# A change to a kernel

A Trainium2 kernel in raw Bass. Each change is traced through the code before it is run; then its result is given, and at the end why.

## The inputs

From the reference program:

~~~python
kernel_name = 'mk_macaron_d1_jaxref_r8_33ad34'
_drawn_inputs = setup_inputs
def setup_inputs(seed: int=0):
    np.random.seed(seed)
    _w = jnp.asarray
    def _L0_attn_setup():
        import jax, jax.numpy as jnp
        import numpy as np
        D_MODEL = 256
        NUM_HEADS = 16
        HEAD_DIM = D_MODEL // NUM_HEADS
        SCALE = HEAD_DIM ** (-0.5)
        ALPHA = 1.0
        key = jax.random.key(seed)
        ks = jax.random.split(key, 9)
        B, T = (2, 256)
        s = 0.02
        w = lambda k: jax.random.normal(k, (D_MODEL, D_MODEL), jnp.float32) * s
        b = lambda k: jax.random.normal(k, (D_MODEL,), jnp.float32) * s
        return {'x': jax.random.normal(ks[0], (B, T, D_MODEL), jnp.float32), 'q_w': w(ks[1]), 'q_b': b(ks[2]), 'k_w': w(ks[3]), 'k_b': b(ks[4]), 'v_w': w(ks[5]), 'v_b': b(ks[6]), 'o_w': w(ks[7]), 'o_b': b(ks[8])}
    _L0_attn_in = _L0_attn_setup()
    def _L0_ffn_setup():
        import jax, jax.numpy as jnp
        import numpy as np
        TOPK = 2
        NORM_TOPK = True
        SCALE = 1.0
        EPS = 1e-09
        key = jax.random.key(seed)
        ks = jax.random.split(key, 9)
        h, i, E = (256, 128, 16)
        std = 0.02
        return {'x': jax.random.normal(ks[0], (1, 256, h), jnp.float32), 'Wr': jax.random.normal(ks[1], (E, h), jnp.float32) * std, 'bias': jnp.zeros((E,), jnp.float32), 'Wg': jax.random.normal(ks[2], (E, h, i), jnp.float32) * std, 'Wu': jax.random.normal(ks[3], (E, h, i), jnp.float32) * std, 'Wd': jax.random.normal(ks[4], (E, i, h), jnp.float32) * std, 'sWg': jax.random.normal(ks[5], (h, i), jnp.float32) * std, 'sWu': jax.random.normal(ks[6], (h, i), jnp.float32) * std, 'sWd': jax.random.normal(ks[7], (i, h), jnp.float32) * std}
    _L0_ffn_in = _L0_ffn_setup()
    _d = {'L0_attn_x': _L0_attn_in['x'], 'L0_attn_q_w': _L0_attn_in['q_w'], 'L0_attn_q_b': _L0_attn_in['q_b'], 'L0_attn_k_w': _L0_attn_in['k_w'], 'L0_attn_k_b': _L0_attn_in['k_b'], 'L0_attn_v_w': _L0_attn_in['v_w'], 'L0_attn_v_b': _L0_attn_in['v_b'], 'L0_attn_o_w': _L0_attn_in['o_w'], 'L0_attn_o_b': _L0_attn_in['o_b'], 'L0_ffn_Wr': _L0_ffn_in['Wr'], 'L0_ffn_bias': _L0_ffn_in['bias'], 'L0_ffn_Wg': _L0_ffn_in['Wg'], 'L0_ffn_Wu': _L0_ffn_in['Wu'], 'L0_ffn_Wd': _L0_ffn_in['Wd'], 'L0_ffn_sWg': _L0_ffn_in['sWg'], 'L0_ffn_sWu': _L0_ffn_in['sWu'], 'L0_ffn_sWd': _L0_ffn_in['sWd']}
    _x0 = _d['L0_attn_x']
    _d['L0_attn_x'] = jax.random.normal(jax.random.fold_in(jax.random.key(seed), 1), (2, 512, 256), dtype=_x0.dtype)
    del _x0
    return _d
def setup_inputs(seed=0):
    import zlib
    import numpy as np
    out = dict(_drawn_inputs(seed))
    spreads = {'L0_ffn_bias': (0.0, 0.8)}
    factors = {'L0_attn_q_w': 8.0,
     'L0_attn_q_b': 64.0,
     'L0_attn_k_w': 8.0,
     'L0_attn_k_b': 22.548,
     'L0_attn_v_b': 8.0,
     'L0_attn_o_b': 2.954,
     'L0_ffn_Wr': 7.39,
     'L0_ffn_Wg': 6.784,
     'L0_ffn_Wu': 6.694,
     'L0_ffn_Wd': 6.69,
     'L0_ffn_sWg': 4.845,
     'L0_ffn_sWu': 4.753,
     'L0_ffn_sWd': 4.769}
    for name, (base, spread) in spreads.items():
        noise = np.random.default_rng([zlib.crc32(name.encode()), seed]).standard_normal(out[name].shape)
        drawn = base * np.exp(spread * noise) if base else spread * noise
        out[name] = jnp.asarray(drawn.astype(out[name].dtype))
    for name, factor in factors.items():
        out[name] = (out[name] * factor).astype(out[name].dtype)
    return out
~~~

## The kernel

This version passes the check below. Parts that the changes do not touch are left out, as marked.

~~~python
from contextlib import ExitStack
import concourse.bass as bass
from concourse import mybir
ALU = mybir.AluOpType
ACT = mybir.ActivationFunctionType
AX = mybir.AxisListType
F32 = mybir.dt.float32
F32R = mybir.dt.float32r
BF16 = mybir.dt.bfloat16
F16 = mybir.dt.float16
I32 = mybir.dt.int32
U32 = mybir.dt.uint32
P = 128
NEG = -3.0e38
def macaron_kernel(nc, x, q_w, k_w, v_w, o_w, qk_b, v_b, o_b, r_w, r_b, experts, masks, out):
    B, SEQ, D = x.shape
    E = experts.shape[0] - 1
    F = experts.shape[2] // 6
    N = B * SEQ
    NT = N // P
    KT = D // P
    NP_ = NT // 2
    H, HD = 16, 16
    QT = SEQ // P
    NB = (2 * N + E * (P - 1)) // P
# ... lines 26 to 29 left out
    EPS_LN, EPS_TOP = 1e-5, 1e-9
    WE = KT * 2 * F + D
    GU = 2 * F
    XW = D + 1
    NOWHERE = 1 << 29
    STK = 6 * HD
    STM = STK + 2
    STD = STM + 3
    VW = HD + 1
    assert (P, KT, F, NB, QT) == (128, 2, 128, 31, 4)
    x_v = x.rearrange("b (t p) d -> p (b t) d", p=P)
    out_v = out.rearrange("b (t p) d -> p (b t) d", p=P)
    slots_x = nc.dram_tensor("slots_x", (NB * P, XW), F32, kind="Internal").ap()
    results = nc.dram_tensor("results", (2 * 2 * N, D), F32, kind="Internal").ap()
    parts_d = nc.dram_tensor("parts_d", (2, KT, B, 3, P, SEQ), BF16, kind="Internal").ap()
    with ExitStack() as ctx:
        def sb(name, shape, dt=F32, to=ctx):
            return to.enter_context(nc.sbuf_tensor(name, shape, dt))
        def sem(name):
            return ctx.enter_context(nc.semaphore(name))
        bank = [ctx.enter_context(nc.psum_tensor(f"bank{i}", [P, 512], F32)) for i in range(8)]
        wh = sb("wh", [P, E + 1, WE], F32R)
        r0 = ExitStack()
        w_raw = sb("w_raw", [P, E + 1, WE], F32, r0)
        r0.close()
        wl = sb("wl", [P, E + 1, WE], F32R)
        rw = [sb(f"rw_{i}", [P, KT, E], F32R) for i in "hl"]
        rw_s = sb("rw_s", [P, KT, E])
        res = sb("res", [P, NT, D])
# ... lines 59 to 63 left out
        ones_b = sb("ones_b", [P, P], BF16)
        below_b = sb("below_b", [P, P], BF16)
# ... lines 66 to 76 left out
        qkb = sb("qkb", [P, 2, KT])
        vb = sb("vb", [P, D])
        ob = sb("ob", [P, D])
        rb = sb("rb", [P, E])
        dn = sb("dn", [P, E])
        kk = sb("kk", [P, NT])
        lt = sb("lt", [P, E, E], BF16)
        bno = sb("bno", [1, NB])
        mx = sb("mx", [P, NT])
        rsum = sb("rsum", [P, NT])
        top = sb("top", [P, 2, NT])
        fst = sb("fst", [P, NT])
        gate = sb("gate", [P, 2, NT])
        nblk = sb("nblk", [P, E])
        base = sb("base", [P, E])
        incl = sb("incl", [1, E])
        bex = sb("bex", [1, NB])
        bexi = sb("bexi", [1, NB + 1], I32)
        slot = sb("slot", [P, 2, NT], U32)
        r1 = ExitStack()
        xnT = [sb(f"xnT_{i}", [P, KT, N], F32R, r1) for i in "hl"]
        r1.close()
        r1 = ExitStack()
        sb("below_wa", [P, 2 * KT * N], F32, r1)
        r0 = ExitStack()
        wa_raw = [sb(f"wa_raw{j}", [P, KT, D], F32, r0) for j in "qkv"]
        r0.close()
        wa_l = [sb(f"wa{j}_l", [P, KT, D], F32R, r1) for j in "qkv"]
        wa = [[sb(f"wa{j}_h", [P, KT, D], F32R, r1), wa_l[j]] for j in range(3)]
        r1.close()
        ct = [sb(f"ct{i}", [P, 1280]) for i in range(6)]
        r2 = ExitStack()
        r0 = ExitStack()
# ... lines 110 to 115 stand in the diff
        sg = [sb(f"sg{i}", [P, F], F32, r2) for i in range(2)]
        hm = [sb(f"hm{i}", [P, F], F32, r2) for i in range(2)]
        hT = [[sb(f"hT{j}_{i}", [P, P], F32R, r2) for i in "hl"] for j in range(2)]
        ysb = [sb(f"ysb{i}", [P, D], F32, r2) for i in range(RING)]
        zeros = sb("zeros", [P, XW], F32, r2)
        lgT = sb("lgT", [E, N], F32, r2)
        lg = sb("lg", [P, NT, E], F32, r2)
        pr = sb("pr", [P, NT, E], F32, r2)
        tmp = sb("tmp", [P, NT, E], F32, r2)
        oh = sb("oh", [P, 2, NT, E], F32, r2)
        ohs = sb("ohs", [P, NT, E], BF16, r2)
        big = sb("big", [P, NB * E], F32, r2)
        iota_i = sb("iota_i", [P, 512], I32, r2)
        r2.close()
        r3 = ExitStack()
        sb("below_xo", [P, 4 * G * SEQ], BF16, r3)
        xo = [sb(f"xo_{i}", [P, KT, SEQ], F32R, r3) for i in "hl"]
        r3.close()
        stk_k, stk_q = [], []
        for i in range(3):
            stk_k.append(sb(f"stk_k{i}", [STD, G, SEQ], BF16))
            stk_q.append(sb(f"stk_q{i}", [STD, G, SEQ], BF16))
        r4 = ExitStack()
        negm = [sb(f"negm{i}", [P, 2, G * QT], BF16, r4) for i in range(2)]
        mmax = [sb(f"mmax{i}", [P, G * QT], F32, r4) for i in range(2)]
        mT = [sb(f"mT{i}", [2 * G * QT, P], BF16, r4) for i in range(2)]
        rc = sb("rc", [P, QT, G], F32, r4)
        r3 = ExitStack()
# ... lines 144 to 148 left out
        r3.close()
        r3 = ExitStack()
        osb = [sb(f"osb{i}", [P, 512], F32, r3) for i in range(2)]
        wo_h = sb("wo_h", [P, KT, D], F32R, r3)
        r0 = ExitStack()
        wo_raw = sb("wo_raw", [P, KT, D], F32, r0)
        r0.close()
        wo = [wo_h, sb("wo_l", [P, KT, D], F32R, r3)]
        r3.close()
        r4.close()
        sb("below_v", [P, 3584], F32)
        V = sb("V", [P, NT, H * VW + 16])
        s_x = [sem(f"s_x{r}") for r in range(NP_)]
        s_small = sem("s_small")
        s_const = sem("s_const")
        s_w = [sem(f"s_w{q}") for q in range(E + 1)]
        s_whi = sem("s_whi")
        s_wlo_p = sem("s_wlo_p")
        s_wlo_v = sem("s_wlo_v")
        s_rw = sem("s_rw")
        s_zero = sem("s_zero")
        s_fill = sem("s_fill")
        s_dv = sem("s_dv")
        s_pool = sem("s_pool")
        s_mv = sem("s_mv")
        s_dev = sem("s_dev")
        s_xn = sem("s_xn")
        s_tr = sem("s_tr")
        s_thi = sem("s_thi")
        s_tlo = sem("s_tlo")
        s_rt = sem("s_rt")
        s_lt = sem("s_lt")
        s_lr = sem("s_lr")
# ... lines 182 to 189 stand in the diff
        s_xt = sem("s_xt")
        s_xth = sem("s_xth")
        s_xtl = sem("s_xtl")
        s_gu = sem("s_gu")
        s_sg = sem("s_sg")
        s_hm = sem("s_hm")
        s_ht = sem("s_ht")
        s_hth = sem("s_hth")
        s_htl = sem("s_htl")
        s_y = sem("s_y")
        s_ysh = sem("s_ysh")
# ... lines 201 to 207 stand in the diff
        s_wah = sem("s_wah")
        s_wap = sem("s_wap")
        s_qkb = sem("s_qkb")
        s_vone = sem("s_vone")
        s_msk = sem("s_msk")
        s_row = sem("s_row")
        s_dec = sem("s_dec")
        s_resb = sem("s_resb")
        s_qk = sem("s_qk")
        s_ph = sem("s_ph")
        s_pr = sem("s_pr")
        s_pm = sem("s_pm")
        s_pl = sem("s_pl")
        s_pd = [sem(f"s_pd{i}") for i in range(8)]
        s_vp = sem("s_vp")
        s_v = sem("s_v")
        s_stk = [sem(f"s_stk{i}") for i in range(3)]
        s_s = sem("s_s")
        s_max = sem("s_max")
        s_nm = sem("s_nm")
        s_mt = sem("s_mt")
        s_mts = sem("s_mts")
        s_mr = [sem(f"s_mr{i}") for i in range(2)]
        s_st = sem("s_st")
        s_exp = sem("s_exp")
        s_pv = sem("s_pv")
        s_ot = sem("s_ot")
# ... lines 235 to 244 left out
        NJ = NT + NB
# ... lines 246 to 252 left out
        def three(eng, to, xs, ws, ins):
            terms = [(k, a, b) for k in range(KT) for a, b in ((0, 0), (0, 1), (1, 0))] if ins is None else ins
            for i, (k, a, b) in enumerate(terms):
                mm = eng.matmul(to, xs(k, a), ws(k, b), start=i == 0, stop=i == len(terms) - 1)
            return mm
# ... lines 258 to 268 left out
        def over_blocks(step):
            for b in range(NB + 3):
                step(b, [0 <= b - k < NB for k in range(4)])
        block = ctx.enter_context(nc.Block())
        @block.sync
        def _(sp):
            def load_x(r):
                sp.dma_start(res[:, 2 * r:2 * r + 2, :], x_v[:, 2 * r:2 * r + 2, :]).then_inc(s_x[r], 16)
            def load_expert(q):
                sp.dma_start(w_raw[:, order[q], :], experts[order[q]]).then_inc(s_w[q], 16)
            for r in range(NP_):
                load_x(r)
            sp.dma_start(rw_s[:], r_w).then_inc(s_small, 16)
            sp.dma_start(rb[:], r_b.partition_broadcast(P)).then_inc(s_small, 16)
            sp.dma_start(qkb[:], qk_b).then_inc(s_small, 16)
            sp.dma_start(vb[:], v_b.partition_broadcast(P)).then_inc(s_small, 16)
            sp.dma_start(ob[:], o_b.partition_broadcast(P)).then_inc(s_small, 16)
            at = SEQ + 1
            sp.dma_start(masks_s[:, 0:P], masks[:, at:at + P]).then_inc(s_msk, 16)
            sp.dma_start(masks_s[0:3, P:P + SEQ], masks[0:3, at + P:at + P + SEQ]).then_inc(s_msk, 16)
            sp.dma_start(masks_s[32:37, P:P + SEQ], masks[3:8, at + P:at + P + SEQ]).then_inc(s_msk, 16)
            for q in range(3):
                load_expert(q)
            sp.dma_start(dec[:], masks[:, 0:at]).then_inc(s_msk, 16)
            for q in range(3, 11):
                load_expert(q)
            sp.wait_ge(s_zero, 3)
            sp.dma_start(slots_x.rearrange("(p a) d -> p a d", p=P),
                         zeros[:, None, :].to_broadcast([P, NB, XW])).then_inc(s_fill, 16)
            for q in range(11, E + 1):
                load_expert(q)
            for j, w in enumerate((q_w, k_w, v_w)):
                sp.dma_start(wa_raw[j][:], w).then_inc(s_was[j], 16)
            def blocks(f):
                def load(q, r):
                    sp.dma_start(xb[r][:], slots_x[bass.ds((q * RING + r) * P, P), :]).then_inc(s_xb[r], 16)
                def step(q, r):
                    sp.wait_ge(s_xt, q * RING + (r + f * NB + 1))
                    sp.wait_ge(s_yi, q * RING + (r + f * NB + 1))
                    load(q + 1, r)
                for i in range(4):
                    sp.wait_ge(s_sc[i], 16 * NT // 2 * (f + 1))
                for b in range(RING):
                    load(0, b)
                with sp.Fori(0, NB // RING - 1) as n:
                    for r in range(RING):
                        step(n, r)
                for r in range(NB % RING):
                    step(NB // RING - 1, r)
            def load_results(f):
                for r in range(RING):
# ... lines 320 to 328 stand in the diff
                    c, m, op = it // 4, it // 2 % 2, it % 2
                    sp.dma_start(parts_d[op, m, c].rearrange("i p t -> p i t"), part[it % 5][:])\
                        .then_inc(s_pd[it], 16)
                def load_stacks(g):
                    c, hg = g // 4, g % 4
                    for it in (4 * c + hg // 2 * 2, 4 * c + hg // 2 * 2 + 1):
                        sp.wait_ge(s_pd[it], 16)
                    if g == 0:
                        sp.wait_ge(s_cmb, NT)
                    if g >= 3:
                        sp.wait_ge(s_st, 3 * G * (g - 2))
                    for op, stk in ((1, stk_k), (0, stk_q)):
                        row = 0
                        for a, n in ((0, 3), (1, 2), (2, 1)):
                            src = parts_d[op, hg // 2, c].rearrange("i (d h) t -> d i h t", d=HD)
                            src = src[:, :, hg % 2 * G:(hg % 2 + 1) * G, :].rearrange("d i h t -> d i (h t)")
                            src = src[:, a:a + 1, :].to_broadcast([HD, n, G * SEQ]) if op else src[:, 0:n, :]
                            dst = stk[g % 3][row:row + n * HD, :, :].rearrange("p h t -> p (h t)")
                            sp.dma_start(dst, src).then_inc(s_stk[g % 3], 16)
                            row += n * HD
                def decay_rows(i):
                    for to, own in ((stk_k[i][STM:STD, :, :], rows_k), (stk_q[i][STK:STD, :, :], rows_q)):
                        n = own.shape[0]
                        sp.dma_start(to, own[:, None, :].to_broadcast([n, G, SEQ])).then_inc(s_dec, 16)
                def store_maxima(g):
                    sp.wait_ge(s_mts, g + 1)
                    dst = stk_k[g % 3][STK:STM, :, :].rearrange("a u (i t) -> a (u i) t", t=P)
                    sp.dma_start(dst, mT[g % 2][:]).then_inc(s_mr[g % 2], 16)
# ... lines 357 to 362 left out
                sp.wait_ge(s_row, 3)
# ... lines 364 to 369 left out
                store_maxima(1)
                for g in range(3, NG):
                    load_stacks(g)
                    store_maxima(g - 1)
                store_maxima(NG - 1)
            blocks(0)
            load_results(0)
            attention()
            blocks(1)
            load_results(1)
            for t in range(NT):
                sp.wait_ge(s_cmb, NT + t + 1)
                sp.dma_start(out_v[:, t, :], res[:, t, :]).then_inc(s_out, 16)
            sp.wait_ge(s_out, 16 * NT)
        @block.gpsimd
        def _(pool):
            steps = [0]
            def link(ins):
                steps[0] += 1
                ins.then_inc(s_pool, 1)
                pool.wait_ge(s_pool, steps[0])
            pool.memset(eps[:], EPS_LN).then_inc(s_zero, 1)
            pool.memset(zeros[:, 0:D], 0.0).then_inc(s_zero, 1)
            pool.memset(zeros[:, D:XW].bitcast(I32), NOWHERE).then_inc(s_zero, 1)
            link(pool.memset(ident[:], 0.0))
            pool.affine_select(out=ident[:], in_=ident[:], compare_op=ALU.not_equal, fill=1.0, base=0,
                               pattern=[[-1, P]], channel_multiplier=1).then_inc(s_const, 1)
            link(pool.iota(iota_i[:, 0:E], pattern=[[-1, E]], base=E, channel_multiplier=0))
# ... lines 398 to 406 stand in the diff
            link(pool.affine_select(out=below_b[:], in_=ones_b[:], compare_op=ALU.is_gt, fill=0.0, base=0,
                                    pattern=[[1, P]], channel_multiplier=-1))
            pool.tensor_copy(ident_b[:], ident[:]).then_inc(s_const, 1)
            link(pool.iota(to_row[:], pattern=[[P, 4 * NT]], base=0, channel_multiplier=1))
            def split_low(q):
                e = order[q]
                pool.wait_ge(s_whi, q + 1)
                pool.tensor_tensor(wl[:, e, :], w_raw[:, e, :], wh[:, e, :].bitcast(F32), ALU.subtract)\
                    .then_inc(s_wlo_p, 1)
            def scatter(f):
                for k in range(2):
                    for half in range(2):
                        tiles = range(half * NT // 2, (half + 1) * NT // 2)
                        if k:
                            pool.wait_ge(s_sc[half], 16 * len(tiles) * (f + 1))
                        elif half == 0:
                            pool.wait_ge(s_xn, NP_ * (2 * f + 1))
# ... lines 424 to 430 stand in the diff
                            where = bass.IndirectOffsetOnAxis(ap=slot[:, k, t:t + 1], axis=0)
                            pool.indirect_dma_start(slots_x, where, xn[:, t, :], None)\
                                .then_inc(s_sc[2 * k + half], 16)
            def scatter_results(f):
                def step(b, live):
                    if live[0]:
                        pool.wait_ge(s_xb[b % RING], 16 * (f * ((NB - b % RING + RING - 1) // RING) + b // RING + 1))
                        pool.tensor_copy(yi[b % (2 * RING)][:], xb[b % RING][:, D:XW].bitcast(U32)).then_inc(s_yi, 1)
                    if live[3]:
                        c = b - 3
                        pool.wait_ge(s_ye, f * NB + c + 1)
                        pool.wait_ge(s_yi, f * NB + c + 1)
                        where = bass.IndirectOffsetOnAxis(ap=yi[c % (2 * RING)][:], axis=0)
                        pool.indirect_dma_start(results, where, ysb[c % RING][:], None, bounds_check=4 * N - 1,
                                                oob_is_err=False).then_inc(s_ys[c % RING], 16)
                over_blocks(step)
            pool.memset(V[:], 1.0).then_inc(s_vone, 1)
            pool.wait_ge(s_small, 80)
            pool.tensor_scalar(qkb[:, 0, :], qkb[:, 0, :], HD ** -0.5, None, ALU.mult).then_inc(s_qkb, 1)
            for q in POOL_LOWS:
                split_low(q)
            scatter(0)
            scatter_results(0)
            for it in range(8):
                pool.wait_ge(s_pm, it + 1)
                pool.tensor_tensor(part[it % 5][:, 2, :], pq[it % 2][:], part[it % 5][:, 1, :], ALU.subtract)\
                    .then_inc(s_pl, 1)
            for t in range(NT):
                pool.tensor_tensor(res[:, t, :], res[:, t, :], ob[:], ALU.add).then_inc(s_resb, 1)
# ... lines 460 to 469 left out
        def _(act):
# ... lines 471 to 498 left out
            def ffn(f):
                load_table(ACT.Exp)
                act.wait_ge(s_lg, f + 1)
                act.activation(pr[:], lg[:], ACT.Exp).then_inc(s_ex, 1)
# ... lines 503 to 520 left out
                def step(b, live):
                    j = f * NJ + NT + b
                    if live[0]:
                        act.wait_ge(s_xt, f * NB + b + 1)
                        if b < 2:
                            act.wait_ge(s_gu, j - 1)
                        act.activation(xT[b % 2][0][:], bank[b % 2][:, 0:D].rearrange("p (k t) -> p k t", k=KT),
# ... lines 528 to 590 left out
            for n in range(NH):
                for i, (a, b) in enumerate(((0, 512), (512, 1024), (1024, 1280))):
# ... lines 593 to 595 left out
                    act.activation(ct[n % 6][:, a:b], bank[2 + i][:, 0:b - a], ACT.Exp, bias=dec_b if i else 0.0)\
# ... lines 597 to 615 left out
        def _(pe):
            def turn(n, r):
                if r >= 2 and n < 2:
                    pe.wait_ge(s_tlo, number(n, r - 2))
                for k in range(KT):
                    for t in range(2):
                        mm = pe.transpose(turn_bank(n, r)[:, (2 * k + t) * P:(2 * k + t + 1) * P],
                                          xn[:, 2 * r + t, k * P:(k + 1) * P], ident[:])
                mm.then_inc(s_tr, 1)
            def rows(t):
                return lambda k, a: xnT[a][:, k, t * P:(t + 1) * P]
            def gate_up(j, par, first, xs, ws):
                if not first:
                    pe.wait_ge(s_hm, j - 1)
                three(pe, bank[2 + par][:, 0:GU], xs, ws, None).then_inc(s_gu, 1)
            def hidden_turn(j, par, first):
                pe.wait_ge(s_hm, j + 1)
                if not first:
                    pe.wait_ge(s_htl, j - 1)
                pe.transpose(bank[4 + par][:, 0:P], hm[par][:], ident[:]).then_inc(s_ht, 1)
            def down(j, par, wd):
                pe.wait_ge(s_htl, j + 1)
                three(pe, bank[6 + par][:, 0:D], lambda k, a: hT[par][a][:], lambda k, b: wd(b),
                      [(0, 0, 0), (0, 0, 1), (0, 1, 0)]).then_inc(s_y, 1)
            def logits(n, r):
                pe.wait_ge(s_tlo, number(n, r))
                mm = three(pe, bank[4 + r // 2][0:E, r % 2 * 2 * P:(r % 2 + 1) * 2 * P],
                           lambda k, a: rw[a][:, k, :],
                           lambda k, b: xnT[b][:, k, 2 * r * P:2 * (r + 1) * P], None)
                if r % 2:
                    mm.then_inc(s_rt, 1)
            def logits_turn(f, i):
                pe.wait_ge(s_lt, 2 * f + i + 1)
                for t in range(4 * i, 4 * i + 4):
                    mm = pe.transpose(bank[6][:, t * E:(t + 1) * E], lgT[:, t * P:(t + 1) * P], ident[0:E, 0:E])
                mm.then_inc(s_lr, 1)
# ... lines 652 to 668 stand in the diff
                    j = f * NJ + i
                    if i < NT:
                        gate_up(j, j % 2, f == 0 and i < 2, rows(i), w_s)
                    if 0 <= i - 1 < NT:
                        hidden_turn(j - 1, (j - 1) % 2, f == 0 and i - 1 < 2)
                    if 0 <= i - 2 < NT:
                        if i - 2 >= 2:
                            pe.wait_ge(s_ysh, f * NT + i - 3)
                        down(j - 2, j % 2, lambda b: (wh, wl)[b][:, E, KT * GU:WE])
                pe.wait_ge(s_ysh, (f + 1) * NT)
                if f == 0:
                    pe.wait_ge(s_wlo_v, len(VEC_LOWS))
# ... lines 681 to 686 stand in the diff
                        regs = [pe.alloc_register(f"expert{f}_{i}") for i in range(b, min(b + RING, NB))]
                        pe.load(regs, bexi[0:1, b:b + len(regs)])
                        for i, reg in enumerate(regs):
                            at[b + i] = pe.snap(reg, donate=True, min_val=0, max_val=(E - 1) * WE)
                    if live[0]:
                        pe.wait_ge(s_xb[b % RING], 16 * (f * ((NB - b % RING + RING - 1) // RING) + b // RING + 1))
                        if b < 2 and f:
                            pe.wait_ge(s_xtl, n - 1)
                        for k in range(KT):
                            mm = pe.transpose(bank[b % 2][:, k * P:(k + 1) * P],
                                              xb[b % RING][:, k * P:(k + 1) * P], ident[:])
                        mm.then_inc(s_xt, 1)
                    if live[1]:
                        pe.wait_ge(s_xtl, n)
                        gate_up(j - 1, (j - 1) % 2, b - 1 >= 2, lambda k, a: xT[(b - 1) % 2][a][:, k, :],
                                lambda k, c: whl[c][:, bass.ds(at[b - 1] + k * GU, GU)])
                    if live[2]:
                        hidden_turn(j - 2, j % 2, b - 2 >= 2)
                    if live[3]:
                        if f or b >= 5:
                            pe.wait_ge(s_ye, n - 4)
                        down(j - 3, (j - 3) % 2, lambda c: whl[c][:, bass.ds(at[b - 3] + KT * GU, D)])
                over_blocks(step)
            pe.wait_ge(s_const, 1)
            for r in range(NP_):
                pe.wait_ge(s_xn, r + 1)
                turn(0, r)
# ... lines 714 to 720 left out
            def v_products(tiles):
                for t in tiles:
                    if t >= 2:
                        pe.wait_ge(s_v, t - 1)
                    three(pe, bank[4 + t % 2 * 2][:, 0:D], rows(t), lambda k, b: wa[2][b][:, k, :], None)\
# ... lines 726 to 740 left out
            def scores_t(n, i):
# ... lines 742 to 747 left out
                if i == 0:
                    pe.matmul(bank[2][:], ident_b[:], dec_d[:, None, :].to_broadcast([P, QT, P]), start=True,
                              stop=False, skip_group_check=True)
                    for j in range(QT):
                        tile = slice(j * P, (j + 1) * P)
                        mm = pe.matmul(bank[2][:, tile], q[0:STM, u, tile], k[0:STM, u, tile], start=False,
                                       stop=True, skip_group_check=True)
                else:
                    for j, (b, at) in behind.items():
                        if b == 2 + i:
                            mm = pe.matmul(bank[b][:, at:at + SEQ - (j + 1) * P], q[:, u, j * P:(j + 1) * P],
                                           k[:, u, (j + 1) * P:SEQ], start=True, stop=True)
                mm.then_inc(s_st, 1)
# ... lines 761 to 766 left out
            def times_v(g, j, behind_it):
# ... lines 768 to 773 left out
                for u in range(G):
                    n, h = G * g + u, G * hg + u
                    mm = pe.matmul(bank[6][32 * u:32 * u + 32, lo:hi], V[:, c * QT + j, h * VW:h * VW + 32],
                                   ct[n % 6][:, at:at + hi - lo], start=j == 0, stop=not behind_it,
                                   skip_group_check=True)
                if j == QT - 1:
                    mm.then_inc(s_pv, 1)
            v_steps = {(0, 1): ((0, False),), (0, 2): ((0, True),), (0, 3): ((1, False),),
                       (1, 0): ((1, True),), (1, 1): ((2, False), (2, True)), (1, 2): ((3, False),)}
            def out_turn(g):
# ... lines 784 to 787 left out
                for i in range(QT):
                    mm = pe.transpose(bank[7][:, i * P:(i + 1) * P], osb[g % 2][:, i * P:(i + 1) * P], ident[:])
                mm.then_inc(s_otr, 1)
# ... lines 791 to 814 left out
            def project(t):
# ... lines 816 to 818 left out
                three(pe, bank[o_bank[t // QT][t % 2]][:, 0:D], own, lambda k, b: wo[b][:, k, :], None)\
# ... lines 820 to 873 left out
        def _(dve):
            steps = [0]
            def link(ins):
                steps[0] += 1
                ins.then_inc(s_dv, 1)
                dve.wait_ge(s_dv, steps[0])
# ... lines 880 to 885 left out
            def statistics(r):
                for t in (2 * r, 2 * r + 1):
                    ins = dve.bn_stats(stats[:, t, :], res[:, t, :])
                link(ins)
                for t in (2 * r, 2 * r + 1):
                    ins = dve.bn_aggr(mv[:, t, :], stats[:, t, :])
                ins.then_inc(s_mv, 1)
            def normal_rows(n, r):
                dve.wait_ge(s_dev, NP_ * n + r + 1)
                link(dve.reciprocal(rstd[:, 2 * r:2 * r + 2], dev[:, 2 * r:2 * r + 2]))
                for t in (2 * r, 2 * r + 1):
                    ins = dve.tensor_scalar(xn[:, t, 0:D], res[:, t, :], mv[:, t, 0:1], rstd[:, t:t + 1],
                                            ALU.subtract, ALU.mult)
                ins.then_inc(s_xn, 1)
            def turn_low(n, r):
                dve.wait_ge(s_thi, number(n, r))
                src = turn_bank(n, r)[:].rearrange("p (k t) -> p k t", k=KT)
                dve.tensor_tensor(turned(n, r, 1), src, turned(n, r, 0).bitcast(F32), ALU.subtract).then_inc(s_tlo, 1)
            def over_e(a):
                return a.unsqueeze(2).to_broadcast([P, NT, E])
            def over_t(a):
                return a[:, None, :].to_broadcast([P, NT, E])
            def route(f):
                dve.wait_ge(s_lr, 2 * f + 2)
                if f == 0:
                    dve.wait_ge(s_const, 2)
                tt, red = dve.tensor_tensor, dve.tensor_reduce
                link(tt(lg[:], bank[6][:, 0:NT * E].rearrange("p (t e) -> p t e", e=E), over_t(rb[:]), ALU.add))
# ... lines 914 to 922 stand in the diff
                        link(dve.scalar_tensor_tensor(out=lg[:].rearrange("p t e -> p (t e)"),
                                                      in0=oh[:, 0].rearrange("p t e -> p (t e)"), scalar=-4.0,
                                                      in1=pr[:].rearrange("p t e -> p (t e)"), op0=ALU.mult,
                                                      op1=ALU.add))
                        src = lg
                    link(red(top[:, k, :], src[:], AX.X, ALU.max))
                    link(tt(tmp[:], src[:], over_e(top[:, k, :]), ALU.is_equal))
                    link(tt(tmp[:], tmp[:], over_t(dn[:]), ALU.mult))
# ... lines 931 to 943 stand in the diff
                link(red(nblk[:], cnt, AX.X, ALU.add))
# ... lines 945 to 963 stand in the diff
                dve.wait_ge(s_sg, j + 1)
                if not first:
                    dve.wait_ge(s_ht, j - 1)
                dve.tensor_tensor(hm[par][:], sg[par][:], bank[2 + par][:, F:GU], ALU.mult).then_inc(s_hm, 1)
            def hidden_low(j, par):
                dve.wait_ge(s_hth, j + 1)
                dve.tensor_tensor(hT[par][1][:], bank[4 + par][:, 0:P], hT[par][0][:].bitcast(F32), ALU.subtract)\
                    .then_inc(s_htl, 1)
            def ffn(f):
                route(f)
                for i in range(NT + 3):
                    j = f * NJ + i
                    if i < NT:
                        times_up(j, j % 2, f == 0 and i < 2)
                    if 0 <= i - 1 < NT:
                        hidden_low(j - 1, (j - 1) % 2)
                    if 0 <= i - 3 < NT:
                        dve.wait_ge(s_y, j - 2)
                        dve.scalar_tensor_tensor(out=res[:, i - 3, :], in0=bank[6 + (j - 3) % 2][:, 0:D], scalar=0.5,
                                                 in1=res[:, i - 3, :], op0=ALU.mult, op1=ALU.add).then_inc(s_ysh, 1)
                    if f == 0 and i + 2 < len(VEC_LOWS):
                        split_low(i + 2)
                if f == 0:
                    for j in range(3):
                        dve.wait_ge(s_wah, j + 1)
                        dve.scalar_tensor_tensor(out=wa[j][1][:], in0=wa_raw[j][:], scalar=1.0 if j else HD ** -0.5,
                                                 in1=wa[j][0][:].bitcast(F32), op0=ALU.mult, op1=ALU.subtract)\
                            .then_inc(s_wap, 1)
                def step(b, live):
                    j = f * NJ + NT + b
                    if live[0]:
                        dve.wait_ge(s_xth, f * NB + b + 1)
                        dve.tensor_tensor(xT[b % 2][1][:], bank[b % 2][:, 0:D].rearrange("p (k t) -> p k t", k=KT),
                                          xT[b % 2][0][:].bitcast(F32), ALU.subtract).then_inc(s_xtl, 1)
                    if live[1]:
                        times_up(j - 1, (j - 1) % 2, b - 1 >= 2)
                    if live[2]:
                        hidden_low(j - 2, j % 2)
                    if live[3]:
                        r = (b - 3) % RING
                        dve.wait_ge(s_y, j - 2)
                        if f or b - 3 >= RING:
                            dve.wait_ge(s_ys[r], 16 * ((NB - r + RING - 1) // RING * f + (b - 3) // RING))
                        dve.tensor_copy(ysb[r][:], bank[6 + (j - 3) % 2][:, 0:D]).then_inc(s_ye, 1)
                over_blocks(step)
                dve.wait_ge(s_ysh, NT * (f + 1))
            def combine(f, r):
# ... lines 1011 to 1020 stand in the diff
                dve.wait_ge(s_x[r], 16)
            def router_low():
                dve.wait_ge(s_small, 80)
                dve.wait_ge(s_rw, 1)
                dve.tensor_tensor(rw[1][:], rw_s[:], rw[0][:].bitcast(F32), ALU.subtract).then_inc(s_rw, 1)
            for r in range(NP_ + 2):
                if r < NP_:
                    loaded(r)
                    statistics(r)
                if 1 <= r <= NP_:
                    normal_rows(0, r - 1)
                if r == NP_:
                    router_low()
                if r >= 2:
                    turn_low(0, r - 2)
            for i in range(2):
                split_low(i)
            ffn(0)
            def part_rest(it):
                m, op = it // 2 % 2, it % 2
                dve.wait_ge(s_ph, it + 1)
                if it >= 2:
                    dve.wait_ge(s_pl, it - 1)
                dve.scalar_tensor_tensor(out=pq[it % 2][:], in0=bank[2 + it % 2][:], scalar=qkb[:, op, m:m + 1],
                                         in1=part[it % 5][:, 0, :], op0=ALU.add, op1=ALU.subtract)\
                    .then_inc(s_pr, 1)
            def v_rows(tiles):
                for t in tiles:
                    dve.wait_ge(s_vp, t + 1)
                    to = V[:, t, 0:H * VW].rearrange("p (h w) -> p h w", w=VW)[:, :, 0:HD]
                    dve.tensor_tensor(to, bank[4 + t % 2 * 2][:, 0:D].rearrange("p (h w) -> p h w", w=HD),
                                      vb[:].rearrange("p (h w) -> p h w", w=HD), ALU.add).then_inc(s_v, 1)
            combine(0, 0)
            dve.wait_ge(s_cmb, 2)
# ... lines 1055 to 1057 left out
            dve.wait_ge(s_cmb, 4)
# ... lines 1059 to 1063 left out
            dve.wait_ge(s_cmb, 6)
# ... lines 1065 to 1070 left out
            dve.wait_ge(s_cmb, 8)
# ... lines 1072 to 1078 left out
            def maximum(n, i):
# ... lines 1080 to 1083 left out
                dve.tensor_tensor_reduce(s_i, s_i, dec[:, SEQ - w:SEQ], 1.0, NEG,
                                         ALU.add, ALU.max, mmax[g % 2][:, n % G * QT + i:n % G * QT + i + 1])\
                    .then_inc(s_max, 1)
            def negated(g):
# ... lines 1088 to 1090 left out
                link(dve.tensor_scalar(negm[g % 2][:, 0, :], mmax[g % 2][:], -1.0, None, ALU.mult))
                dve.scalar_tensor_tensor(out=negm[g % 2][:, 1, :], in0=mmax[g % 2][:], scalar=-1.0,
                                         in1=negm[g % 2][:, 0, :], op0=ALU.mult, op1=ALU.subtract)\
                    .then_inc(s_nm, 1)
            def normalise(g):
# ... lines 1096 to 1101 left out
                link(dve.reciprocal(rc[:], src[:, :, :, HD]))
                to = att[:, c * QT:(c + 1) * QT, hg * G * HD:(hg + 1) * G * HD].rearrange("p i (u w) -> p i u w", w=HD)
                dve.tensor_tensor(to, src[:, :, :, 0:HD], rc[:].unsqueeze(3).to_broadcast([P, QT, G, HD]), ALU.mult)\
# ... lines 1105 to 1125 left out
            def projected(r):
                for t in (2 * r, 2 * r + 1):
                    dve.wait_ge(s_o, t + 1)
                    dve.tensor_tensor(res[:, t, :], bank[o_bank[t // QT][t % 2]][:, 0:D], res[:, t, :], ALU.add)\
# ... lines 1130 to 1168 left out
def _masks():
# ... lines 1170 to 1179 left out
    return np.concatenate([behind, p - 127.0, diagonal, rows], axis=1).astype(np.float32)
# ... lines 1181 to 1209 left out
~~~

## The check

Each version is built for the chip and then run in the instruction-level simulator with its race detector on. The run must end, and the outputs must be finite and agree with the reference within bounds. A version can fail by a data race, a semaphore race, a deadlock, NaN or inf, wrong values, a read of memory that it has not written, or a refusal by the build. The simulator fills memory that was never written with NaN and refuses most reads of bytes that still belong to an earlier tile. The race detector takes semaphore waits and drains, with what follows from them, as order. Queue order serves between TensorE's matmuls and transposes, except in the row-tile case below; on another engine it does not order a compute instruction's write after an earlier compute instruction's read, whatever the distance. It also counts as data races, when nothing orders them, two engines on one PSUM bank and 32-partition quadrant, reads included; two matmuls from different row tiles of one tiling mode into one bank and quadrant; and two Pool instructions in which different Q7 cores both read or both write the same 16 partitions, the cores being counted from each operand's start partition. A wait on an engine's compute instruction covers its earlier compute instructions. Most reads of SBUF or PSUM bytes last written under another tensor's name are refused, padding included.

## Change 1, to the kernel above

~~~diff
--- before.py
+++ after.py
@@ -110,6 +110,9 @@
         masks_s = sb("masks_s", [P, P + SEQ], F32, r0)
         r0.close()
         yg = [sb(f"yg{i}", [P, 2, D], F32, r2) for i in range(4)]
+        r0 = ExitStack()
+        yg += [sb(f"yg{i}", [P, 2, D], F32, r0) for i in range(4, NT)]
+        r0.close()
         xb = [sb(f"xb{i}", [P, XW], F32, r2) for i in range(RING)]
         yi = [sb(f"yi{i}", [P, 1], U32, r2) for i in range(2 * RING)]
         xT = [[sb(f"xT{j}_{i}", [P, KT, P], F32R, r2) for i in "hl"] for j in range(2)]
@@ -182,8 +185,10 @@
         s_lg = sem("s_lg")
         s_ex = sem("s_ex")
         s_oh = sem("s_oh")
+        s_cnt = sem("s_cnt")
         s_rk = sem("s_rk")
         s_slot = sem("s_slot")
+        s_bex = sem("s_bex")
         s_sc = [sem(f"s_sc{i}") for i in range(4)]
         s_to = sem("s_to")
         s_xb = [sem(f"s_xb{i}") for i in range(RING)]
@@ -201,7 +206,7 @@
         s_ye = sem("s_ye")
         s_yi = sem("s_yi")
         s_ys = [sem(f"s_ys{i}") for i in range(RING)]
-        s_yg = [sem(f"s_yg{i}") for i in range(4)]
+        s_yg = [sem(f"s_yg{i}") for i in range(NT)]
         s_cm0 = sem("s_cm0")
         s_cmb = sem("s_cmb")
         s_was = [sem(f"s_was{i}") for i in range(3)]
@@ -320,9 +325,7 @@
                     sp.wait_ge(s_ys[r], 16 * ((NB - r + RING - 1) // RING) * (f + 1))
                 rows_v = results.rearrange("(f k t p) d -> f t p k d", f=2, k=2, p=P)
                 for t in range(NT):
-                    if t >= 4:
-                        sp.wait_ge(s_cmb, NT * f + t - 3)
-                    sp.dma_start(yg[t % 4][:], rows_v[f, t]).then_inc(s_yg[t % 4], 16)
+                    sp.dma_start(yg[t][:], rows_v[f, t]).then_inc(s_yg[t], 16)
             def attention():
                 def store_parts(it):
                     sp.wait_ge(s_pl, it + 1)
@@ -398,9 +401,9 @@
             link(pool.tensor_copy(dn[:], iota_i[:, 0:E]))
             link(pool.iota(iota_i[:, 0:NT], pattern=[[P, NT]], base=0, channel_multiplier=0))
             link(pool.tensor_copy(kk[:], iota_i[:, 0:NT]))
-            link(pool.iota(iota_i[0:1, 0:NB], pattern=[[1, NB]], base=0, channel_multiplier=0))
+            link(pool.iota(iota_i[0:1, 0:NB], pattern=[[P, NB]], base=0, channel_multiplier=0))
             link(pool.tensor_copy(bno[:], iota_i[0:1, 0:NB]))
-            link(pool.memset(lt[:], 1.0))
+            link(pool.memset(lt[:], float(P)))
             link(pool.affine_select(out=lt[:], in_=lt[:], compare_op=ALU.is_gt, fill=0.0, base=0,
                                     pattern=[[1, E], [-1, E]], channel_multiplier=0))
             link(pool.memset(ones_b[:], 1.0))
@@ -424,7 +427,7 @@
                         pool.tensor_copy(xn[:, tiles[0]:tiles[-1] + 1, D].bitcast(I32),
                                          to_row[:, 2 * f + k, tiles[0]:tiles[-1] + 1]).then_inc(s_to, 1)
                         pool.wait_ge(s_to, 4 * f + 2 * k + half + 1)
-                        pool.wait_ge(s_slot, f + 1)
+                        pool.wait_ge(s_slot, 2 * f + k + 1)
                         if f == 0 and k == 0 and half == 0:
                             pool.wait_ge(s_fill, 16)
                         for t in tiles:
@@ -652,17 +655,18 @@
             def ffn(f):
                 pe.wait_ge(s_oh, f + 1)
                 flat = ohs[:].rearrange("p t e -> p (t e)")
-                pe.matmul(bank[3][:, 0:NT * E], below_b[:], flat, start=True, stop=False, skip_group_check=True)
-                for s in range(1, NT):
-                    pe.matmul(bank[3][:, s * E:NT * E], ones_b[:], flat[:, 0:(NT - s) * E], start=False,
-                              stop=s == NT - 1, skip_group_check=True)
                 for t in range(NT):
                     mm = pe.matmul(bank[4][:, 0:E], ones_b[:], flat[:, t * E:(t + 1) * E], start=t == 0,
                                    stop=t == NT - 1)
+                mm.then_inc(s_cnt, 1)
+                pe.matmul(bank[3][:, 0:NT * E], below_b[:], flat, start=True, stop=False, skip_group_check=True)
+                for s in range(1, NT):
+                    mm = pe.matmul(bank[3][:, s * E:NT * E], ones_b[:], flat[:, 0:(NT - s) * E], start=False,
+                                   stop=s == NT - 1, skip_group_check=True)
                 mm.then_inc(s_rk, 1)
                 if f == 0:
                     pe.wait_ge(s_wlo_v, 1)
-                pe.wait_ge(s_slot, f + 1)
+                pe.wait_ge(s_slot, 2 * f + 1)
                 def w_s(k, b):
                     return (wh, wl)[b][:, E, k * GU:(k + 1) * GU]
                 for i in range(NT + 2):
@@ -681,6 +685,7 @@
                     pe.wait_ge(s_wlo_p, len(POOL_LOWS))
                 whl = [w[:].rearrange("p e n -> p (e n)") for w in (wh, wl)]
                 at = {}
+                pe.wait_ge(s_bex, f + 1)
                 def step(b, live):
                     j, n = f * NJ + NT + b, f * NB + b
                     if b % RING == 0 and b < NB:
@@ -914,9 +919,6 @@
                 link(red(mx[:], lg[:], AX.X, ALU.max))
                 tt(lg[:], lg[:], over_e(mx[:]), ALU.subtract).then_inc(s_lg, 1)
                 dve.wait_ge(s_ex, f + 1)
-                link(red(mx[:], pr[:], AX.X, ALU.add))
-                link(dve.reciprocal(rsum[:], mx[:]))
-                link(tt(pr[:], pr[:], over_e(rsum[:]), ALU.mult))
                 for k in range(2):
                     src = pr
                     if k:
@@ -931,13 +933,9 @@
                     link(red(fst[:], tmp[:], AX.X, ALU.max))
                     link(tt(oh[:, k], over_t(dn[:]), over_e(fst[:]), ALU.is_equal))
                 tt(ohs[:], oh[:, 0], oh[:, 1], ALU.add).then_inc(s_oh, 1)
-                link(tt(fst[:], top[:, 0, :], top[:, 1, :], ALU.add))
-                link(dve.tensor_scalar(fst[:], fst[:], EPS_TOP, None, ALU.add))
-                link(dve.reciprocal(rsum[:], fst[:]))
-                link(dve.scalar_tensor_tensor(out=gate[:], in0=top[:], scalar=0.5,
-                                              in1=rsum[:, None, :].to_broadcast([P, 2, NT]),
-                                              op0=ALU.mult, op1=ALU.mult))
-                dve.wait_ge(s_rk, f + 1)
+                link(red(mx[:], pr[:], AX.X, ALU.add))
+                link(dve.reciprocal(rsum[:], mx[:]))
+                dve.wait_ge(s_cnt, f + 1)
                 cnt = big[:, 0:E * NT].rearrange("p (e k) -> p e k", k=NT)
                 link(tt(cnt, bank[4][:, 0:E].unsqueeze(2).to_broadcast([P, E, NT]),
                         kk[:, None, :].to_broadcast([P, E, NT]), ALU.is_gt))
@@ -945,19 +943,26 @@
                 before = big[:, 0:E * E].rearrange("p (e g) -> p e g", g=E)
                 link(tt(before, nblk[:, None, :].to_broadcast([P, E, E]), lt[:], ALU.mult))
                 link(red(base[:], before, AX.X, ALU.add))
-                link(dve.tensor_scalar(nblk[:], base[:], float(P), None, ALU.mult))
-                link(tt(tmp[:], bank[3][:, 0:NT * E].rearrange("p (t e) -> p t e", e=E), over_t(nblk[:]), ALU.add))
+                dve.wait_ge(s_rk, f + 1)
+                link(tt(tmp[:], bank[3][:, 0:NT * E].rearrange("p (t e) -> p t e", e=E), over_t(base[:]), ALU.add))
                 for k in range(2):
                     link(tt(oh[:, k], oh[:, k], tmp[:], ALU.mult))
-                with nc.allow_low_precision(reason="sums of whole numbers, exact in float32"):
-                    link(red(slot[:], oh[:], AX.X, ALU.add))
+                    with nc.allow_low_precision(reason="sums of whole numbers, exact in float32"):
+                        red(slot[:, k], oh[:, k], AX.X, ALU.add).then_inc(s_slot, 1)
                 link(tt(incl[0:1, 0:E - 1], base[0:1, 1:E], base[0:1, 1:E], ALU.max))
                 ends = big[0:1, 0:NB * (E - 1)].rearrange("p (b e) -> p b e", e=E - 1)
                 link(tt(ends, incl[:, None, 0:E - 1].to_broadcast([1, NB, E - 1]),
                         bno[:].unsqueeze(2).to_broadcast([1, NB, E - 1]), ALU.is_le))
                 with nc.allow_low_precision(reason="sums of whole numbers, exact in float32"):
                     link(red(bex[:], ends, AX.X, ALU.add))
-                dve.tensor_scalar(bexi[:, 0:NB], bex[:], float(WE), None, ALU.mult).then_inc(s_slot, 1)
+                dve.tensor_scalar(bexi[:, 0:NB], bex[:], float(WE), None, ALU.mult).then_inc(s_bex, 1)
+                link(tt(top[:], top[:], rsum[:, None, :].to_broadcast([P, 2, NT]), ALU.mult))
+                link(tt(fst[:], top[:, 0, :], top[:, 1, :], ALU.add))
+                link(dve.tensor_scalar(fst[:], fst[:], EPS_TOP, None, ALU.add))
+                link(dve.reciprocal(rsum[:], fst[:]))
+                link(dve.scalar_tensor_tensor(out=gate[:], in0=top[:], scalar=0.5,
+                                              in1=rsum[:, None, :].to_broadcast([P, 2, NT]),
+                                              op0=ALU.mult, op1=ALU.mult))
             def hidden(j, par):
                 dve.wait_ge(s_sg, j + 1)
             def times_up(j, par, first):
@@ -1011,10 +1016,10 @@
                 for k in range(2):
                     for t in (2 * r, 2 * r + 1):
                         if k == 0:
-                            dve.wait_ge(s_yg[t % 4], 16 * (2 * f + t // 4 + 1))
+                            dve.wait_ge(s_yg[t], 16 * (f + 1))
                         else:
                             dve.wait_ge(s_cm0, NT * f + t + 1)
-                        dve.scalar_tensor_tensor(out=res[:, t, :], in0=yg[t % 4][:, k, :],
+                        dve.scalar_tensor_tensor(out=res[:, t, :], in0=yg[t][:, k, :],
                                                  scalar=gate[:, k, t:t + 1], in1=res[:, t, :], op0=ALU.mult,
                                                  op1=ALU.add).then_inc((s_cm0, s_cmb)[k], 1)
             def loaded(r):
~~~

### Trace

1. Hunks in order.
 - `yg` grows from 4 to 8 tiles. The new four are allocated in a nested stack closed at once, so `xb` and what follows lie on their bytes.
 - New semaphores `s_cnt` and `s_bex`; `s_yg` grows to `NT`.
 - `load_results` loses its `s_cmb` wait and uses one tile per `t`.
 - `bno` steps by 128 and `lt` holds 128.0.
 - Pool waits `s_slot >= 2f+k+1`.
 - PE: counts into bank 4 first (`s_cnt`), ranks into bank 3 second (`s_rk`), wait `s_slot >= 2f+1`, new wait on `s_bex`.
 - DVE: softmax scaling and gates move to the end of `route`; `slot` is made per `k`; `bexi` increments `s_bex`.
 - `combine` reads `yg[t]` after `16*(f+1)`.

2. Numbers: N = 1024, NT = 8, NP_ = 4. One `yg` tile is 2*256*4 = 2048 bytes, so `yg4..7` cover bytes 8192..16384 of the region after `ct`. `xb` is 1028 bytes each and the four `xT` tiles 1024 each; RING's line is left out. With RING = 4, 4112 + 32 + 4096 = 8240, so the cover is `xb`, `yi` and `xT`. A smaller RING reaches into `sg`, a larger one stays within these. The later r2 tensors already pass byte 16384, so the peak does not grow.

3. Does the DMA into `yg4..7` at f = 0 overrun readers of `xb`, `yi`, `xT`? SP first runs `sp.wait_ge(s_ys[r], ...)` for every r, the full count of scatters. A scatter of block c follows `pool.wait_ge(s_ye, ...)`; DVE's `s_ye` copy follows `s_y`; that PE matmul comes after the block's transposes (readers of `xb`) and gate matmuls (readers of `xT`). A wait on block 30's matmul covers earlier PE work. `yi` is read by Pool's copy chain and by the scatters that `s_ys` itself counts. `sg` and `hm` are read before `s_hm` and `s_ht`, also behind `s_y`. The `s_ys` waits close this.

4. Does f = 1 reload `xb` over `yg4..7` before the first combine has read them? `blocks(1)` waits `s_sc[i] >= 64*2`. Those scatters follow `pool.wait_ge(s_xn, NP_ * 3)`, the third normalisation on DVE, behind combine(0). Ordered. On names: `xb` is fully rewritten by its load (`XW` columns), `yi` by Pool's copy, `xT[..][0]` and `[1]` by ACT and DVE, all before reading. No stale name is read.

5. The removed wait `s_cmb >= NT*f + t - 3` also ordered SP after the first four combines. At f = 1, `yg[t]` is overwritten after `s_ys` of f = 1, which follows combine(0) by step 4. At f = 0, attention's stacks lie on this region: with G = 4 each is 4*512*2 = 4096 bytes, so `stk_k0, stk_q0` cover 0..8192 and `stk_k1, stk_q1` cover 8192..16384, the new tiles exactly. `xo` starts at 4*4*512*2 = 16384, just past them. `load_stacks(0)` has `sp.wait_ge(s_cmb, NT)`, and later SP work follows it. Could `decay_rows(1)` run earlier? Its calls are in omitted lines, and `s_row` alone would not order it. For `decay_rows(0)` the same risk existed with `yg0..3`, so its call lies behind some order; where call 1 stands is not visible.

6. `s_yg[t]`: one DMA per f, +16 each, waits at 16 then 32. The second DMA is issued after DVE passed the first wait, by step 4, so no two increments share a wait. Four extra plus two new semaphores leave the printed list under the 256 on the core, of which some are reserved.

7. Constants. `bno[b] = 128b`, up to 3840. `lt` of 128.0 is exact in bf16. `base[e]` is now 128 times the earlier block count, so `tmp = rank + base` equals the old `rank + base*128`. `ends`: `base[e+1] <= 128b` is the old test scaled on both sides. `bex` and `bexi` keep their values.

8. PE start: after `s_oh`, bank 4 gets 8 matmuls; the last increments `s_cnt`. Then bank 3 gets 1 + 7; the last, s = 7, increments `s_rk`. DVE reads bank 4 after `s_cnt` while PE writes bank 3: different banks, no collision. DVE reads bank 3 only after `dve.wait_ge(s_rk, f + 1)`. Each bank has one accumulation group, opened by its own `start=True`.

9. When does PE reuse bank 3? `gate_up` with par = 1 comes after `s_slot >= 2f+1`. That increment comes from `red(slot[:, 0], ...)`, issued after the linked `tt(tmp, bank[3]...)`. Bank 4's DVE read is earlier still. For f = 0 the values are 1, 2; for f = 1 they are 3, 4, and PE waits 1 and 3. Holds.

10. PE reads `bexi` in `pe.load` only after `pe.wait_ge(s_bex, f + 1)`; the `bexi` instruction itself makes that increment. PE's earlier start on the shared expert needs no late route result: `hidden_turn` waits `s_hm`, which DVE reaches after `route`. DVE's own waits, `s_cnt` and `s_rk`, stand on PE before `s_slot`. No cycle.

11. Pool: k = 0 waits 2f+1, k = 1 waits 2f+2, matching the two `slot` reductions. DVE writing `slot[:, 1]` beside a scatter reading `slot[:, 0]` touches other bytes. The f = 1 writes of `slot` follow `s_sc` of f = 0 through SP's loads and `s_yg`.

12. DVE hazards. `red(slot[:, 0])` is unlinked but writes only `slot`; the next linked op touches `oh[:, 1]`. Its read of `oh[:, 0]` is covered by later links. `ohs` reads `oh` unlinked, then seven links follow before `oh` is multiplied. The `bexi` op is unlinked and nothing after it writes `bex` until f = 1. `mx` is overwritten by the sum after the unlinked subtract read it; ACT's `s_lg`/`s_ex` pair orders that. `top`, `fst` and `rsum` are each linked in the new tail.

13. Values. Without scaling, `pr` = exp(lg - max) lies in (0, 1], so subtracting 4 still removes the winner: 1 - 4 = -3. The second pass finds the runner-up exactly, since 0*-4 + pr = pr. `top` is then multiplied by 1/sum before the EPS_TOP sum, giving the same gates up to rounding. `pr` is not altered before `red(mx, pr)`. `gate` is written last and read in `combine` on the same engine after its own link. The new `top` multiply has two SBUF inputs of matching shape [P, 2, NT], legal for DVE.

14. Weighing. No printed line shows a fault. The riskiest access is the DMA into `yg4..7` over `xb`/`xT` and the later stacks; the `s_ys` waits, the `s_xn` chain and `sp.wait_ge(s_cmb, NT)` close it, except for the unseen place of `decay_rows(1)`, where a data race would be the way to fail. The forecast is a pass.

Verdict before the run: it passes the check (chance of passing: 80 in 100).

### Result

The version passed the check.

## Why change 1 passed

A near version failed with a data race:

~~~text
RaceCondition: Single-core race (core 0)
WRITE(xnT_h) without proper synchronization with prior op WRITE(ct0) that updates s_yg4 to 16, but this WRITE only waited on s_yg4 >= 0. The prior op is SDMA packets on HWDGE queue of SP (qSPDynamicHW) engines 0,1,2,3,4,5,6,7,8,9,10,11,12,13,14,15 (#69 on engine 0).
Prior Instruction I-175 :  SP DMACopy out=[dt.float32@ct0_set:[[1280, 128], [256, 2], [1, 256]]] in=[dt.float32@results_set+131072:[[256, 128], [262144, 2], [1, 256]]] queue=qSPDynamicHW mode=Copy oob_is_err=True cce_op=AluOpType.bypass single_packet=False ant_dge_precooked=True  update:S[s_yg4]+=16
[cut]
~~~

From that version to this one:

~~~diff
--- before.py
+++ after.py
@@ -106,10 +106,12 @@
         r1.close()
         ct = [sb(f"ct{i}", [P, 1280]) for i in range(6)]
-        yg_late = [ct[i][:, 0:2 * D].rearrange("p (k d) -> p k d", k=2) for i in range(4)]
         r2 = ExitStack()
         r0 = ExitStack()
         masks_s = sb("masks_s", [P, P + SEQ], F32, r0)
         r0.close()
-        yg = [sb(f"yg{i}", [P, 2, D], F32, r2) for i in range(4)] + yg_late
+        yg = [sb(f"yg{i}", [P, 2, D], F32, r2) for i in range(4)]
+        r0 = ExitStack()
+        yg += [sb(f"yg{i}", [P, 2, D], F32, r0) for i in range(4, NT)]
+        r0.close()
         xb = [sb(f"xb{i}", [P, XW], F32, r2) for i in range(RING)]
         yi = [sb(f"yi{i}", [P, 1], U32, r2) for i in range(2 * RING)]
@@ -324,5 +326,5 @@
                 rows_v = results.rearrange("(f k t p) d -> f t p k d", f=2, k=2, p=P)
                 for t in range(NT):
-                    sp.dma_start(yg[t][:, :, :], rows_v[f, t]).then_inc(s_yg[t], 16)
+                    sp.dma_start(yg[t][:], rows_v[f, t]).then_inc(s_yg[t], 16)
             def attention():
                 def store_parts(it):
~~~

It could most easily have broken in the bytes given to the four extra `yg` tiles, because `load_results` now issues all eight loads with no `s_cmb` wait between them. The allocation of `yg4` to `yg7` in the nested stack under `r2` keeps this right. It puts them after `ct`, over `xb` and what is allocated after it (with RING = 4, `yi` and `xT`). Their earlier users are finished by the `s_ys` waits, and `xb` is next loaded only after the second round of `s_sc`. The stacks that later take the same bytes are loaded behind `sp.wait_ge(s_cmb, NT)`.

The near version put the late tiles in `yg_late`, slices of `ct[0]` to `ct[3]`. `ct` begins where the closed `xnT` region began, so `ct0` and `xnT_h` share bytes. I-175 loads `results` from offset 131072 = 4 * 128 * 256, which is tile 4, into `ct0`.

The attention's `xnT_h` is rebuilt from the first rows. `combine(0, 0)` and `combine(0, 1)`, which come before it, wait for no load beyond `s_yg[0]` to `s_yg[3]`, so that write "only waited on s_yg4 >= 0". The writing instruction is not printed; it is likely the one behind `s_thi`. The deciding rule, from the check, is that, pairs of TensorE's matmuls and transposes apart, a write must be ordered after an earlier write to the same bytes by semaphore waits or drains, with what follows from them.

On a chip. No chip run of this version is shown, and a pass in the simulator leaves that open.

The trace in hindsight. The forecast was right. Steps 2 to 5 decided it: they placed the new tiles at bytes 8192 to 16384 after `ct`, then ordered the old readers, the later `xb` load and the stacks. The near version's fault is a question of the same kind, but over `xnT`, which lies in the region under `ct` and which the tiles of this version do not touch. The trace did not need it.

No step's conclusion proved false. Step 3 has one slip: Pool's `tensor_copy` reads `xb` and writes `yi`, so only the scatters read `yi`; they are the ones `s_ys` counts, and the ordering stands. Recounted: 4112 + 32 + 4096 = 8240, the stacks at 4096 bytes each, `xo` at 16384, and 30 * 128 = 3840.

Step 2 guessed RING, whose line is left out. Step 5 left the place of `decay_rows(1)` open; the pass settles that doubt for the checker's run only.

To carry over. When a prefetch gains buffers by borrowing bytes of other tensors and loses its pacing wait, list every tensor that shares those bytes, and check that its next writer waits for the last load and its reader, as well as that earlier users are done.
